# A change to a kernel

A Trainium2 kernel in raw Bass. Each change is traced through the code before it is run; then its result is given, and at the end why.

## The inputs

From the reference program:

~~~python
kernel_name = 'mk_metaformer_d2_conv_nhwc512_r4_e36d92'
~~~

The reference program's inputs, by name, type and shape:

~~~text
x: float32 [8, 32, 64, 128]
L0_conv_w1r: float32 [32, 32, 32, 32]
L0_conv_w1i: float32 [32, 32, 32, 32]
L0_conv_w2r: float32 [32, 32, 32, 32]
L0_conv_w2i: float32 [32, 32, 32, 32]
L1_conv_lin_w: float32 [4, 128, 128]
L1_conv_lin_b: float32 [4, 128]
L1_conv_bn_g: float32 [4, 128]
L1_conv_bn_b: float32 [4, 128]
L1_conv_bn_m: float32 [4, 128]
L1_conv_bn_v: float32 [4, 128]
L1_ffn_Wg: float32 [128, 8]
L1_ffn_bg: float32 [8]
L1_ffn_W1: float32 [8, 128, 512]
L1_ffn_b1: float32 [8, 512]
L1_ffn_W2: float32 [8, 256, 128]
L1_ffn_b2: float32 [8, 128]
~~~

## The kernel

This version passes the check below. Parts that the changes do not touch are left out, as marked.

~~~python
from contextlib import ExitStack
import numpy as np
import concourse.bass as bass
from concourse import mybir
F32 = mybir.dt.float32
F32R = mybir.dt.float32r
BF16 = mybir.dt.bfloat16
I32 = mybir.dt.int32
U32 = mybir.dt.uint32
ALU = mybir.AluOpType
ACT = mybir.ActivationFunctionType
AXX = mybir.AxisListType.X
P = 128
B, H, W, C = 8, 32, 64, 128
# ... lines 15 to 37 left out
NP2 = HP // 2
# ... lines 39 to 85 left out
def build(nc, t, out):
    with ExitStack() as ctx:
# ... lines 88 to 94 left out
        ident = sb("ident", [P, P])
# ... lines 96 to 100 left out
        mixed = spectral_conv(nc, t, sb, pb, sem, x_sb, ident, minus_half, routing, par_rows, s_par)
        routing.allocate(sb)
        with ExitStack() as a:
            weights = synthesis_and_weights(nc, t, sb, pb, sem, ident, minus_half, a, mixed, par_rows, s_par, routing)
            opcode_and_spikes(nc, t, sb, pb, sem, x_sb, ident, minus_half, weights, slots, routing)
        experts(nc, t, sb, pb, sem, x_sb, ident, slots, routing, out)
# ... lines 107 to 122 left out
        self.orders = kept[:, 0:8].rearrange("p a f -> p (a f)").rearrange("p (b h r m) -> p b h r m", b=B, h=HP, r=2)
# ... lines 124 to 164 left out
def spectral_conv(nc, t, sb, pb, sem, x_sb, ident, minus_half, routing, par_rows, s_par):
    coef = nc.dram_tensor("coefficients", [H, L, M // MQ, MQ * RB], F32, kind="Internal").ap()
    mixed = nc.dram_tensor("mixed", [2, L2, P, M // 4 * 16], F32, kind="Internal").ap()
    with ExitStack() as both:
# ... lines 169 to 172 left out
        with ExitStack() as a:
# ... lines 174 to 203 left out
            with nc.Block() as block:
                @block.sync
                def _(sp):
                    sp.dma_start(ident[:, :], t["identity"]).then_inc(s_const, 16)
# ... lines 208 to 264 left out
                def _(pe):
# ... lines 266 to 270 left out
                    for pair in range(B // 2):
                        for k in range(2):
                            g0 = (pair * 2 + k) * G
                            def transposes(g):
                                pe.wait_ge(s_yT, g0 + g + 1)
                                for q in range(G):
                                    ins = nc.tensor.transpose(ps_t[:, g % 2, q * P:(q + 1) * P],
                                                              x_sb[:, (pair * 2 + k) * HP + g * G + q, 0:C], ident[:, :])
# ... lines 279 to 439 left out
def synthesis_and_weights(nc, t, sb, pb, sem, ident, minus_half, keep, mixed, par_rows, s_par, routing):
# ... lines 441 to 444 left out
    einv = sb("einv", [P, 2 * C], at=keep)
    orders = routing.orders.rearrange("p b h r (m j) -> p m r b h j", j=4)
    with ExitStack() as a:
# ... lines 448 to 476 left out
        with nc.Block() as block:
            @block.sync
            def _(sp):
                sp.dma_start(lw[:, :, :], t["L1_conv_lin_w"].rearrange("i d c -> d i c")).then_inc(s_load, 16)
                sp.dma_start(psyn[:, :, :], t["legendre_synthesis"].rearrange("p (m q) -> p m q", m=M)).then_inc(s_psyn, 16)
                sp.dma_start(einv[:, :], t["fourier_inverse"]).then_inc(s_einv, 16)
# ... lines 483 to 527 left out
            def _(pe):
                pe.wait_ge(s_par, 80)
                nc.tensor.transpose(ps_p[:, :], par_rows[:, :], ident[0:20, 0:20]).then_inc(s_pt, 1)
                pe.wait_ge(s_scaled, 1)
                for i in range(4):
                    nc.tensor.transpose(ps_w[:, i * C:(i + 1) * C], lw[:, i, :], ident[:, :])
                for i in range(4):
                    ins = nc.tensor.transpose(ps_b[:, i * C:(i + 1) * C], bpart[:, i, :], ident[:, :])
# ... lines 536 to 547 left out
    return wqkv, wo, bias, ones, einv, s_einv
def opcode_and_spikes(nc, t, sb, pb, sem, x_sb, ident, minus_half, weights, slots, routing):
    wqkv, wo, bias, ones, einv, s_einv = weights
# ... lines 551 to 556 left out
    with ExitStack() as a:
# ... lines 558 to 584 left out
        ps_kv = pb("ps_kv", [P, 2, G * C], at=a)
        ps_o = pb("ps_o", [P, 512], at=a)
        ps_y = pb("ps_y2", [P, 512], at=a)
# ... lines 588 to 593 left out
        before = sb("before", [P, P], BF16, at=a)
# ... lines 595 to 629 left out
        s_ca = sem("c_added")
# ... lines 631 to 669 left out
        s_kvm = sem("e_key_values_masked")
# ... lines 671 to 674 left out
        s_y = sem("e_output_projected")
        s_sgy = sem("e_output_signs")
# ... lines 677 to 688 left out
        def grid_bank(u):
            return (ps_o if u % 2 == 0 else ps_y)[:, :]
        def orders_turned(pe, i, g):
            need(pe, s_chT, (i - 1) * 2 + g + 1)
            for q in range(G):
                ins = nc.tensor.transpose(ps_kv[:, g, q * P:(q + 1) * P],
                                          h_sb[:, g * G + q, 2 * i:2 * i + 2].rearrange("p h r m -> p (h r m)"), ident[:, :])
            ins.then_inc(s_ct, 1)
        def orders_copied(act, i, g):
            act.wait_ge(s_ct, i * 2 + g + 1)
            need(act, s_cg, ((i - 1) * 2 + g) * 2 + 2)
            nc.scalar.activation(hT[:, g, :], ps_kv[:, g, :], ACT.Copy).then_inc(s_chT, 1)
        def grid(pe, i, g):
            pe.wait_ge(s_chT, i * 2 + g + 1)
            for h in range(2):
                u = (i * 2 + g) * 2 + h
                need(pe, s_ca, u - 1)
                for q in range(2):
                    at = (h * 2 + q) * P
                    ins = nc.tensor.matmul(grid_bank(u)[:, q * 2 * C:(q + 1) * 2 * C], hT[:, g, at:at + P], einv[:, :],
                                           start=True, stop=True)
                ins.then_inc(s_cg, 1)
        def grid_added(dve, i):
            for n in range(4):
# ... lines 713 to 715 left out
                nc.vector.tensor_tensor(rows, rows, grid_bank(u).rearrange("p (b j c) -> p b j c", b=2, j=2), ALU.add).then_inc(s_ca, 1)
        def statistics(dve, n):
            finish_statistics(dve, n, grid_rows(dve, n), None)
        def grid_rows(dve, n):
            return RowStatistics(nc, st, tile(n), lambda q: dve.wait_ge(s_ca, n * 4 + 4) if q == 0 else None)
# ... lines 721 to 828 left out
            assert chain.n == START_LINKS, chain.n
        def route_turned_over(dve, v):
            chain = Chain(dve, s_rspot, v * PLACE_LINKS + START_LINKS)
            wide = lambda x: x.unsqueeze(1).broadcast_to([P, NT, PAIRS])
            nc.vector.scalar_tensor_tensor(base[:, 0:1], upto[:, 1, 15 + PAIRS:], float(P), base[:, 0:1], ALU.mult, ALU.add)
            nc.vector.scalar_tensor_tensor(end[:, 0, :], fresh[:, :], float(P), start[:, :], ALU.mult, ALU.add)
            nc.vector.tensor_tensor(back[:, :], opened[:, :], start[:, :], ALU.subtract)
            chain.link(nc.vector.tensor_tensor(place[:, 0], ps_rank[:, 0:NT * PAIRS].rearrange("p (q e) -> p q e", e=PAIRS),
                                               wide(fill[:, :]), ALU.add))
            nc.vector.scalar_tensor_tensor(fill[:, :], fresh[:, :], -float(P), filled[:, :], ALU.mult, ALU.add)
            chain.link(nc.vector.scalar_tensor_tensor(place[:, 1], place[:, 0], 0.0, wide(back[:, :]), ALU.is_lt, ALU.mult))
            assert chain.n + START_LINKS == HALF_LINKS, chain.n
        def route_place(dve, v):
            chain = Chain(dve, s_rspot, v * PLACE_LINKS + HALF_LINKS)
            wide = lambda x: x.unsqueeze(1).broadcast_to([P, NT, PAIRS])
            chain.link(nc.vector.tensor_tensor(place[:, 0], place[:, 0], wide(start[:, :]), ALU.add))
            chain.link(nc.vector.tensor_tensor(place[:, 0], place[:, 0], place[:, 1], ALU.add))
            chain.link(nc.vector.tensor_tensor(place[:, 0], place[:, 0], chosen[:, 0:NT, :], ALU.mult))
            dve.sem_inc(s_ranked, 1)
            nc.vector.tensor_tensor(end[:, 1, :], end[:, 0, :], opened[:, :], ALU.subtract)
            chain.link(nc.vector.tensor_reduce(spot[:, :], place[:, 0], AXX, ALU.add))
            chain.link(nc.vector.scalar_tensor_tensor(end[:, 1, :], fresh[:, :], 0.0, end[:, 1, :], ALU.is_gt, ALU.mult))
            nc.vector.tensor_copy(routing.pos[:, bass.ds(v * NT, NT)], spot[:, :]).then_inc(s_placed, 1)
            chain.link(nc.vector.tensor_tensor(opened[:, :], opened[:, :], end[:, 1, :], ALU.add))
            assert chain.n + HALF_LINKS == PLACE_LINKS, chain.n
        def weights_folded(dve):
            dve.wait_ge(routing.s_raw, 160)
            dve.wait_ge(routing.s_last, 64)
            for k in range(4):
                nc.vector.tensor_tensor(routing.raw[0:C - 1, k], routing.raw[0:C - 1, k], routing.last[:, k], ALU.subtract).then_inc(s_folded, 1)
        def weights_rest(dve):
            for k in range(4):
                dve.wait_ge(s_wh, k + 1)
                nc.vector.tensor_tensor(routing.lower[:, k], routing.raw[:, k], routing.upper[:, k].bitcast(F32), ALU.subtract).then_inc(s_wl, 1)
        def weights_upper(act):
            for k in range(4):
                act.wait_ge(s_folded, k + 1)
                nc.scalar.activation(routing.upper[:, k], routing.raw[:, k], ACT.Copy).then_inc(s_wh, 1)
        def projected(dve, w, b):
            k = w * B + b
            dve.wait_ge(s_sq, k + 1)
            if b < LAST:
                state = ps_q[:, :, 0:3 * C]
                nc.vector.scalar_tensor_tensor(state, sig_q[:, b % 2], 0.0, state, ALU.is_le, ALU.mult).then_inc(s_rq, 1)
            need(dve, s_o, k - B + 1)
            nc.vector.tensor_scalar(spk[:, b], sig_q[:, b % 2], 0.0, None, ALU.max).then_inc(s_spk, 1)
        def masked(dve, w, bp):
            n = w * 4 + bp
            dve.wait_ge(s_kv, n + 1)
            need(dve, s_o, 2 * n - 2)
            for ip in range(2):
                ins = nc.vector.scalar_tensor_tensor(kvm[:, bp % 2, ip], ps_kv[:, ip], float(4 ** bp), mask[:, :], ALU.mult, ALU.mult)
            ins.then_inc(s_kvm, 1)
        def attended(dve, w, b):
            k = w * B + b
            dve.wait_ge(s_sgo, k + 1)
            if b < LAST:
                state = ps_o[:, 0:2 * P]
                nc.vector.scalar_tensor_tensor(state, sig_o[:, b % 2], 0.0, state, ALU.is_le, ALU.mult).then_inc(s_ro, 1)
            need(dve, s_y, k - 1)
            nc.vector.tensor_scalar(so[:, b % 2], sig_o[:, b % 2], 0.0, float(2 ** b), ALU.max, ALU.mult).then_inc(s_so, 1)
        def output(dve, w, b):
            if b < LAST:
                dve.wait_ge(s_sgy, w * B + b + 1)
                state = ps_y[:, 0:2 * C]
                nc.vector.scalar_tensor_tensor(state, sig_y[:, b % 2], 0.0, state, ALU.is_le, ALU.mult).then_inc(s_ryr, 1)
        def add_into(out, lhs, rhs, first):
            return nc.tensor.matmul(out, lhs, rhs, start=first, stop=True, skip_group_check=True)
        def project(pe, w, b):
            k = w * B + b
            if b % 2 == 0:
                pe.wait_ge(s_zT, w * G + b // 2 + 1)
            if b:
                pe.wait_ge(s_rq, w * LAST + b)
            else:
                need(pe, s_sq, k)
            for j in range(2):
                q, dst = 2 * b + j, ps_q[:, j]
                add_into(dst[:, 0:P], wqkv[:, 0:C], zT[:, q, :], b == 0)
                add_into(dst[:, 0:P], bias[:, 0:C], ones[:, b, :], False)
# ... lines 909 to 914 stand in the diff
            for n in range(4):
                b, j = 2 * bp + n // 2, n % 2
                for ip in range(2):
                    rows = slice(64 * ip, 64 * ip + 64)
                    ins = nc.tensor.matmul(ps_kv[:, ip, n * C:(n + 1) * C], spk[rows, b, j, C:2 * C],
                                           spk[rows, b, j, 2 * C:3 * C], start=True, stop=True)
            ins.then_inc(s_kv, 1)
        def attend(pe, w, b):
            pe.wait_ge(s_kvm, w * 4 + b // 2 + 1)
            if b:
                pe.wait_ge(s_ro, w * LAST + b)
            else:
                need(pe, s_sgo, w * B)
            for j in range(2):
                for ip in range(2):
                    n = (b % 2) * 2 + j
                    ins = add_into(ps_o[:, j * P + ip * 64:j * P + ip * 64 + 64],
                                   kvm[:, (b // 2) % 2, ip, n * C:(n + 1) * C],
                                   spk[:, b, j, ip * 64:ip * 64 + 64], b + j + ip == 0)
            ins.then_inc(s_o, 1)
        def project_out(pe, w, b):
            pe.wait_ge(s_so, w * B + b + 1)
            if b:
                pe.wait_ge(s_ryr, w * LAST + b)
            else:
                need(pe, s_sgy, w * B)
            for j in range(2):
                dst = ps_y[:, j * C:(j + 1) * C]
                for n in range(3):
                    add_into(dst, so[:, b % 2, j * P:(j + 1) * P], wo[:, n, :], b + j + n == 0)
                ins = add_into(dst, ones[:, b, :], bias[:, 3 * C:4 * C], False)
            ins.then_inc(s_y, 1)
        def turn(pe, w, g):
            pe.wait_ge(s_z, w * G + g + 1)
            need(pe, s_zT, w * G + g)
            if g == 0:
                need(pe, s_rz, (w - 3) * G + 3)
            for q in range(G):
                ins = nc.tensor.transpose(ps_t[:, 0, q * P:(q + 1) * P], z[:, g * G + q, :], ident[:, :])
            ins.then_inc(s_tr, 1)
        def route_turn(pe, v, g):
            pe.wait_ge(s_ry, v * G + g + 1)
            if g == 0:
                pe.wait_ge(s_zT, min(v + 3, NP2) * G)
                need(pe, s_rz, v * G - 1)
            elif g == 1:
                need(pe, s_ranked, v)
            else:
                pe.wait_ge(s_rz, v * G + g - 1)
            for q in range(G):
                ins = nc.tensor.transpose(ps_t[:, g % 2, q * P:(q + 1) * P], r_y[:, g * G + q, :], ident[:, :])
            ins.then_inc(s_rt, 1)
        def route_logits(pe, v):
            pe.wait_ge(s_rz, v * G + 4)
            for q in range(NT):
                ins = nc.tensor.matmul(ps_log[:, q * E:(q + 1) * E], rT[:, q, :], wg[:, :], start=True, stop=True)
            ins.then_inc(s_lg, 1)
        def route_rank(pe, v):
            pe.wait_ge(s_ch, v + 1)
            nc.tensor.matmul(ps_rank, before[:, :], chosen[:, :, :].rearrange("p q e -> p (q e)"), start=True, stop=False)
            for d in range(1, NT + 1):
                ins = nc.tensor.matmul(ps_rank[:, d * PAIRS:], every[:, :],
                                       chosen[:, 0:NT + 1 - d, :].rearrange("p q e -> p (q e)"), start=False, stop=(d == NT))
            ins.then_inc(s_rk, 1)
        def scatter(pool, w, q0, q1):
            if q0 == 0:
                pool.wait_ge(s_placed, w + 1)
                pool.wait_ge(s_paid, w + 1)
                if w == 0:
                    pool.wait_ge(routing.s_clear, 16 * 4)
            for q in range(q0, q1):
                routing.scatter(nc, slots, x_sb, w, q)
        def add_output(pool, w, b):
            pool.wait_ge(s_sy, w * B + b + 1)
            rows = xv[:, b, w, :, :]
            nc.gpsimd.tensor_tensor(rows, rows, sy[:, b % 2], ALU.add).then_inc(s_x, 1)
        def gap_of(pool, v):
            pool.wait_ge(s_ch, v + 1)
            nc.gpsimd.tensor_tensor(gap[:, :], top[:, 1], top[:, 0], ALU.subtract).then_inc(s_gap, 1)
        SHARE_LINKS, POWER_LINKS = 5, 3
# ... lines 995 to 1083 left out
        def sign_attended(act, w, b):
# ... lines 1085 to 1087 left out
            nc.scalar.activation(sig_o[:, b % 2], ps_o[:, 0:2 * P], ACT.Sign, bias=under_one[:, 0:1], scale=2.0 ** (1 - b)).then_inc(s_sgo, 1)
        def sign_output(act, w, b):
# ... lines 1090 to 1093 left out
            nc.scalar.activation(sig_y[:, b % 2], ps_y[:, 0:2 * C], ACT.Sign, bias=under_one[:, 0:1], scale=2.0 ** -b).then_inc(s_sgy, 1)
# ... lines 1095 to 1099 left out
        with nc.Block() as block:
# ... lines 1101 to 1277 left out
                        u_rows(act, n, 0, 10)
                    if b == 0 and r >= 1:
                        exponential(act, r - 1)
                    if b == 1 and n < NP2:
                        u_rows(act, n, 10, NT)
                        x_rows(act, n, 0, 4)
                    if b == 2 and n < NP2:
                        x_rows(act, n, 4, 13)
                    if b == 3 and n < NP2:
                        x_rows(act, n, 13, NT)
                    if b == 3 and r >= 0:
                        route_rows(act, r, 0)
                    if b == 4 and r >= 0:
                        route_rows(act, r, 1)
                        route_major(act, r, 0)
                        route_rows(act, r, 2)
                        route_major(act, r, 1)
                    if b == 5 and r >= 0:
                        route_rows(act, r, 3)
                        route_major(act, r, 2)
                        route_major(act, r, 3)
                    if b == 6 and n < NP2:
                        z_rows(act, n, 0)
                        z_rows(act, n, 1)
                    if b == LAST and n < NP2:
                        z_rows(act, n, 2)
                        major(act, n, 0)
                        z_rows(act, n, 3)
                for i in range(NP2 + 1):
                    for b in range(B):
                        k = (i - 1) * B + b
                        if k >= 0:
                            sign_attended(act, i - 1, b)
                        if k >= 1:
                            sign_output(act, *divmod(k - 1, B))
                        if i < NP2:
                            sign_projected(act, i, b)
                        if k >= 1:
                            spike_output(act, *divmod(k - 1, B))
                        behind(i, b)
                sign_output(act, NP2 - 1, LAST)
                spike_output(act, NP2 - 1, LAST)
                exponential(act, NP2 - 2)
                for g in range(G):
                    route_rows(act, NP2 - 1, g)
                for g in range(G):
                    route_major(act, NP2 - 1, g)
                weights_upper(act)
                exponential(act, NP2 - 1)
            @block.tensor
            def _(pe):
                pe.wait_ge(s_einv, 16)
                for i in range(NP2):
                    for g in range(2):
                        orders_turned(pe, i, g)
                    for g in range(2):
                        grid(pe, i, g)
                pe.wait_ge(s_set, 1)
                turn(pe, 0, 0)
                def beside(i, b):
                    n, r = i + 1, i - 2
                    if b == 0 and r >= 1:
                        route_rank(pe, r - 1)
                    if b in (0, 1, 2) and i < NP2:
                        turn(pe, i, b + 1)
                    if b in (4, 5) and r >= 0:
                        route_turn(pe, r, 2 * b - 8)
                        route_turn(pe, r, 2 * b - 7)
                    if b == 6 and r >= 0:
                        route_logits(pe, r)
                    if b == LAST and n < NP2:
                        turn(pe, n, 0)
                for i in range(NP2 + 1):
                    for b in range(B):
                        k = (i - 1) * B + b
                        if k == 0:
                            pe.wait_ge(s_ca, 4 * NP2)
                        if k >= 0:
                            attend(pe, i - 1, b)
                        if k >= 1:
# ... lines 1358 to 1363 stand in the diff
                            key_values(pe, i, b // 2 - 2)
                        beside(i, b)
                project_out(pe, NP2 - 1, LAST)
                route_rank(pe, NP2 - 2)
                for g in range(G):
                    route_turn(pe, NP2 - 1, g)
                route_logits(pe, NP2 - 1)
                route_rank(pe, NP2 - 1)
def experts(nc, t, sb, pb, sem, x_sb, ident, slots, routing, out):
    STEPS, SLOTS, RES = 3 * G, 3, 6
    TURNS = SLOT_TILES // STEPS
    SPARE = SLOT_TILES - USED_TILES
    out_rows = out.rearrange("b h w c -> (b h w) c")
    slot_rows = slots.rearrange("(g q p) c -> p g q c", q=G, p=P)
    with ExitStack() as a:
        upper_w, lower_w = routing.upper, routing.lower
        raw, bp = routing.raw, routing.bias
        table = sb("table", [1, SLOT_TILES, 2], I32, at=a)
        pay = sb("pay", [P, SLOTS, G, XW], at=a)
        index = sb("index", [P, SLOTS, G], U32, at=a)
        u = sb("u_rows", [P, SLOTS, G * P], at=a)
        uTh = sb("uTh", [P, SLOTS, G * P], F32R, at=a)
        uTl = sb("uTl", [P, SLOTS, G * P], F32R, at=a)
        sil = sb("sil", [P, 2, 2, DFF], at=a)
        act_rows = sb("act_rows", [P, 2, 2, DFF], at=a)
        aT = sb("aT", [P, 2, 2 * DFF], at=a)
        part = sb("part", [P, G, C], at=a)
        res = sb("res", [P, RES, C], at=a)
        ps_h = pb("ps_h", [P, 2, 2, 2 * DFF], at=a)
        ps_a = pb("ps_a", [P, 2 * DFF], at=a)
        ps_u = pb("ps_u", [P, G * P], at=a)
        ps_y = pb("ps_y3", [P, 2, 512], at=a)
        s_ones = sem("f_ones_set")
        s_table = sem("f_table_loaded")
        s_in = [sem(f"slot_rows_{k}") for k in range(SLOTS)]
        s_beat = sem("f_beat")
        s_prep = sem("slot_normalised")
        s_turn = sem("slot_transposed")
        s_uh = sem("slot_upper")
        s_ul = sem("slot_rest")
        s_h = sem("slot_hidden")
        s_sil = sem("slot_silu")
        s_act = sem("slot_gated")
        s_at = sem("slot_gated_transposed")
        s_ac = sem("slot_gated_copied")
        s_y = sem("slot_expert_out")
        s_bias_a = sem("slot_first_bias_added")
        s_bias_b = sem("slot_second_bias_added")
        s_part = sem("slot_first_added")
        s_o = sem("slot_result")
        s_out = [sem(f"result_scattered_{k}") for k in range(RES)]
        def need(eng, s, value):
            if not isinstance(value, int) or value > 0:
                eng.wait_ge(s, value)
        def one(at):
            return slice(at, at + 1) if isinstance(at, int) else bass.ds(at, 1)
        with nc.Block() as block:
            @block.sync
            def _(sp):
                def load(i, m):
                    g = i * SLOTS + m
                    need(sp, s_o, (g - 2) * G)
                    sp.dma_start(pay[:, m:m + 1], slot_rows[:, one(g)]).then_inc(s_in[m], 16)
                sp.wait_ge(routing.s_sc, NTILES * 16)
                sp.dma_start(table[:, :, :], slots.rearrange("(t p) c -> p t c", p=P)[0:1, :, OFFA:OFFB + 1].bitcast(I32))\
                    .then_inc(s_table, 16)
                for m in range(SLOTS):
                    load(0, m)
                with sp.Fori(1, TURNS) as i:
                    for m in range(SLOTS):
                        load(i, m)
                for k in range(RES):
                    sp.wait_ge(s_out[k], (USED_TILES - k + RES - 1) // RES * 16)
            @block.gpsimd
            def _(pool):
                def prepare(i, m):
                    g = i * SLOTS + m
                    pool.wait_ge(s_in[m], i * 16 + 16)
                    need(pool, s_turn, g - 2)
                    for q in range(G):
                        n = (m - SLOTS) * G + q
                        need(pool, s_out[n % RES], (i * (STEPS // RES) + n // RES + 1) * 16)
                    pool.sem_inc(s_beat, 1)
                    for q in range(G):
# ... lines 1448 to 1471 left out
            def _(dve):
# ... lines 1473 to 1495 left out
                def first_part(i, m):
# ... lines 1497 to 1499 left out
                    nc.vector.scalar_tensor_tensor(part[:, m % G, :], ps_y[:, k, 0:C], row[:, WA:WA + 1], part[:, m % G, :],
                                                   ALU.mult, ALU.add).then_inc(s_part, 1)
                def result(i, m):
# ... lines 1503 to 1505 left out
                    nc.vector.scalar_tensor_tensor(res[:, m % RES, :], ps_y[:, k, C:2 * C], row[:, WB:WB + 1], part[:, m % G, :],
# ... lines 1507 to 1562 left out
            def _(pe):
                def transposes(i, m):
# ... lines 1565 to 1567 left out
                    for q in range(G):
                        ins = nc.tensor.transpose(ps_u[:, q * P:(q + 1) * P], u[:, m, q * P:(q + 1) * P], ident[:, :])
# ... lines 1570 to 1586 left out
                def turn_gated(n, k):
                    pe.wait_ge(s_act, n + 1)
                    need(pe, s_ac, n)
                    for h in range(4):
                        ins = nc.tensor.transpose(ps_a[:, h * P:(h + 1) * P], act_rows[:, k, h // 2, (h % 2) * P:(h % 2 + 1) * P],
                                                  ident[:, :])
                    ins.then_inc(s_at, 1)
                def expert_out(n, k, at):
                    pe.wait_ge(s_ac, n + 1)
                    need(pe, s_o, n - 1)
                    for e in range(2):
                        dst, col = ps_y[:, k, e * C:(e + 1) * C], bass.ds(at[e], C)
# ... lines 1599 to 1658 left out
~~~

## The check

Each version is built for the chip and then run in the instruction-level simulator with its race detector on. The run must end, and the outputs must be finite and agree with the reference within bounds. A version can fail by a data race, a semaphore race, a deadlock, NaN or inf, wrong values, a read of memory that it has not written, or a refusal by the build. The simulator fills memory that was never written with NaN and refuses most reads of bytes that still belong to an earlier tile.

## Change 1, to the kernel above

~~~diff
--- before.py
+++ after.py
@@ -909,6 +909,17 @@
                 add_into(dst[:, P:3 * P], zT[:, q, :], wqkv[:, C:3 * C], False)
                 ins = add_into(dst[:, P:3 * P], ones[:, b, :], bias[:, C:3 * C], False)
             ins.then_inc(s_qkv, 1)
+        def keep_busy(pe, w, b):
+            def idle_product(bank):
+                nc.tensor.matmul(bank[:, 0:2 * C], ident[:, :], einv[:, :], start=True, stop=True)
+            if w == 0:
+                if b == 0:
+                    pe.wait_ge(s_ca, 4 * NP2)
+                idle_product(ps_o)
+                idle_product(ps_y)
+            else:
+                pe.wait_ge(s_kvm, w * 4 + b // 2 - 2)
+                idle_product(ps_kv[:, 0])
         def key_values(pe, w, bp):
             pe.wait_ge(s_spk, w * B + 2 * bp + 2)
             need(pe, s_kvm, w * 4 + bp)
@@ -1358,6 +1369,8 @@
                             project_out(pe, *divmod(k - 1, B))
                         if i < NP2:
                             project(pe, i, b)
+                        if i < NP2:
+                            keep_busy(pe, i, b)
                         if b in (1, 3) and i:
                             key_values(pe, i - 1, b // 2 + 2)
                         if b in (5, 7) and i < NP2:
~~~

### Trace

1. The diff, hunk by hunk.
   - Hunk 1 adds `keep_busy(pe, w, b)`. Its `idle_product` multiplies `ident[:, :]` by `einv[:, :]` into columns 0:256 of a bank, with `start=True, stop=True` and no increment. For w == 0 the targets are `ps_o` and `ps_y`, behind `pe.wait_ge(s_ca, 4 * NP2)` at b == 0. For w > 0 the target is `ps_kv[:, 0]`, behind `s_kvm >= w * 4 + b // 2 - 2`.
   - Hunk 2 calls it on the PE queue for i < NP2, after `project(pe, i, b)` and before `key_values` and `beside`.

2. Operands. `einv` is `sb("einv", [P, 2 * C], at=keep)`, and `keep` is the outer ExitStack, still open around `opcode_and_spikes`. Its bytes come from `sp.dma_start(einv[:, :], ...)`, and the PE block opens with `pe.wait_ge(s_einv, 16)`. `ident` is already the transposes' identity operand. Both are [128, …] SBUF operands in fp32 (`ident`'s and `einv`'s `sb` calls name no other type). The output is 256 fp32, which is 1 KiB of a 2 KiB bank. `grid` issues the same shape with the same `einv`. The names `ps_o`, `ps_y`, `ps_kv` and `s_kvm` are all in the enclosing function, so the operands are legal and written.

3. w == 0, banks `ps_o` and `ps_y`. Who else touches them at i = 0? `grid_added` on DVE reads `grid_bank(u)`, and each add increments `s_ca`. There are four adds per i, so 4 * NP2 is the full count and every read is complete. `attend` and `project_out` first run for k >= 0 and k >= 1, that is, from i = 1. ACT reads of these banks are `sign_attended` and `sign_output`, called under the same k conditions; DVE's `attended` waits on `s_sgo`, which `sign_attended` raises, and DVE's `output` on `s_sgy`, which `sign_output` raises. For b = 1..7 there is no further wait, and none is needed while only PE writes the two banks.

4. Could the early `s_ca` wait hang? It formerly stood at k == 0, which is i = 1. All `grid` calls precede the loop. The last has u = 4*NP2 - 1 and needs `s_ca >= 4*NP2 - 2`, so DVE is already inside its last `grid_added`, at n = 2. The two remaining adds follow in that same loop of four, and their products are already issued with `ins.then_inc(s_cg, 1)`. Their wait lines are left out, but the adds consume only those grid results and existing rows. No later PE instruction is visible as a condition, so no cycle shows.

5. Do idle products damage accumulation in `ps_o` or `ps_y`? A start matmul clears the bits of the whole bank and then sets them on the written columns, by the Trainium skill's PSUM page. Afterwards columns 0:256 hold set bits and identity results. `attend(0, 0)` then has `b + j + ip == 0` true on its first matmul, which clears the bank again; the other three slices find clear bits and overwrite. `project_out` does the same with `b + j + n == 0`. The leftover values are replaced before `sign_attended` or `sign_output` reads them.

6. w >= 1, `ps_kv` bank 0. PE `key_values` calls in iteration i have numbers n = 4i-2 at b = 1, 4i-1 at b = 3, 4i at b = 5 and 4i+1 at b = 7. DVE `masked` reads the product of n and raises `s_kvm` to n + 1. An idle product must wait for the latest preceding n + 1. For i = 1:
   - b = 0 and 1: the latest is n = 1 (from i = 0, b = 7). Needed 2; the code waits for 4 + 0 - 2 = 2.
   - b = 2 and 3: the latest is n = 2. Needed 3; waits for 3.
   - b = 4 and 5: the latest is n = 3. Needed 4; waits for 4.
   - b = 6 and 7: the latest is n = 4. Needed 5; waits for 5.

   For i = 4 the series is 14, 14, 15, 15, 16, 16, 17, 17 against needs of the same values. For i = 7 (if NP2 is 8) it is 26 through 29, again equal. Each idle write follows the reads.

7. `masked` issues two reads and increments only on ip = 1, whereas the idle product targets ip = 0. Is the ip = 0 read finished when the count arrives? VectorE is a strict FIFO, and the skill's VectorE page says the next op does not start until the pipe empties. The ip = 0 read thus precedes the increment.

8. Does an idle product overwrite a product still wanted? `key_values` comes after `keep_busy` in the same b, and the next idle product waits for that product's `masked`. Its four matmuls per ip all have `start=True`, rewriting all 512 columns, and matmuls complete in program order, so idle data never reaches `masked`.

9. Can the `s_kvm` waits hang? They come earlier than the passing waits: n = 4i-2 is demanded at b = 2, formerly by `key_values` at b = 3. `masked(w, bp)` needs `s_kv >= n + 1` and `s_o >= 2n - 2`. For n = 4i-2 the latter is 8i-6, reached by `attend(i-1, 1)`, issued already. For n = 4i (awaited at b = 6) it is 8i-2, reached by `attend(i-1, 5)`. For n = 4i-3 (awaited at b = 0) it is 8i-8, reached in the previous iteration. All direct conditions precede the wait.

10. The DVE order of the loop is left out. If `masked` stood a whole step late, behind `attended` or `projected` of the next b, or behind a result of `beside` of the same b, a cycle would exist. Placement in the b of its `key_values`, or in the following b behind that b's own attend and project work, is served, since `keep_busy` follows both.

11. Could `ps_log` or `ps_rank` alias these banks? Their allocations are left out. `route_turn` with g == 1 needs `s_ranked`, which suggests the `ps_t` bank, not these. Group checks: the targets' earlier groups all ended with `stop=True`.

12. Weighing. The riskiest access is `idle_product(ps_kv[:, 0])` against `masked`; `pe.wait_ge(s_kvm, w * 4 + b // 2 - 2)` closes it exactly at every b. The residual risk is a deadlock through the unseen DVE order. A pass is the forecast.

Verdict before the run: it passes the check (chance of passing: 83 in 100).

### Result

The version passed the check. It also gave the right result on a Trainium2 chip.

## Why change 1 passed

A near version failed with a data race:

~~~text
PsumBankConflict: PSUM bank conflict (core 0): PE WRITE(ps_y2) and the earlier Activation READ(ps_y2) both use PSUM bank 5, partitions 0-31, and nothing orders them: the earlier instruction is Activation instruction #260 and engine PE is only synchronized with Activation instructions through #247.
Prior Instruction I-5482 : ACT Activation wait:S[e_output_projected]>=1 out=[dt.bfloat16@sig_y_set:[[512, 128], [1, 256]]] in=[dt.float32@ps_y2_set:[[512, 128], [1, 256]], dt.float32@under_one_set:[[1, 128], [1, 1]], 1, 0] func=ActivationFunctionType.Sign  update:S[e_output_signs]++1
[cut]
~~~

From that version to this one:

~~~diff
--- before.py
+++ after.py
@@ -911,8 +911,14 @@
             ins.then_inc(s_qkv, 1)
         def keep_busy(pe, w, b):
-            if w == 0 and b == 0:
-                pe.wait_ge(s_ca, 4 * NP2)
-            for n in range(2 if w == 0 else 1):
-                nc.tensor.matmul((ps_o if n else ps_y)[:, 256:512], ident[:, :], einv[:, :], start=True, stop=True)
+            def idle_product(bank):
+                nc.tensor.matmul(bank[:, 0:2 * C], ident[:, :], einv[:, :], start=True, stop=True)
+            if w == 0:
+                if b == 0:
+                    pe.wait_ge(s_ca, 4 * NP2)
+                idle_product(ps_o)
+                idle_product(ps_y)
+            else:
+                pe.wait_ge(s_kvm, w * 4 + b // 2 - 2)
+                idle_product(ps_kv[:, 0])
         def key_values(pe, w, bp):
             pe.wait_ge(s_spk, w * B + 2 * bp + 2)
@@ -1364,10 +1370,10 @@
                         if i < NP2:
                             project(pe, i, b)
+                        if i < NP2:
+                            keep_busy(pe, i, b)
                         if b in (1, 3) and i:
                             key_values(pe, i - 1, b // 2 + 2)
                         if b in (5, 7) and i < NP2:
                             key_values(pe, i, b // 2 - 2)
-                        if i < NP2:
-                            keep_busy(pe, i, b)
                         beside(i, b)
                 project_out(pe, NP2 - 1, LAST)
~~~

The place most easily broken is an idle write into a bank that another engine is still reading. For w >= 1 the target is `ps_kv[:, 0]`, which `masked` reads. `pe.wait_ge(s_kvm, w * 4 + b // 2 - 2)` keeps it right: for w = 1 it asks 2, 2, 3, 3, 4, 4, 5, 5, exactly the count after the last product issued. That fits only because the call stands before `key_values`; after it, at b = 1, the wait would miss the product just written. For w == 0 the `s_ca` wait covers DVE's adds, and no Sign read of `ps_o` or `ps_y` comes before i = 1.

The near version wrote `(ps_o if n else ps_y)[:, 256:512]`, so for w >= 1 it wrote `ps_y` with no wait on `s_sgy`. The message names PE WRITE(ps_y2) against an Activation Sign waiting for `e_output_projected` >= 1, which is `sign_output(0, 0)`; the PE write is likely the idle product of w = 1, b = 1, the first write to `ps_y` after `project_out(0, 0)`, with only `project(1, 1)` and `key_values(0, 2)` between them. Sign reads columns 0:256, so the columns are disjoint. By the PSUM page the rule is bank × quadrant, not address.

That page also says `start=True` clears the whole bank's written bits, so the running sum in `ps_y` would likely be lost as well (not run).

The trace in hindsight. The forecast was right. Step 6 decided it, with steps 3 and 8: the recounted waits 2 to 5 for i = 1, 14 to 17 for i = 4 and 26 to 29 for i = 7 match `w * 4 + b // 2 - 2`. Step 9's counts 8i-6, 8i-2 and 8i-8 also recount.

Step 7 is too strong: "the next op does not start until the pipe empties". The VectorE page adds that a next op that is not held starts earlier. Its conclusion rests on the strict FIFO, and the checker raised no conflict there.

Step 4 (wait lines of `grid_added`) and step 10 (DVE order) rested on left-out lines; the pass settles both against a deadlock. Step 11's `ps_t` remark was a guess; the run reported no conflict from such sharing.

To carry over. When filler matmuls are added to a PSUM bank, check every other engine's access to that bank and quadrant even at disjoint columns, and recount the wait at the exact call position. Check too that no open accumulation in the bank loses its written bits to `start=True`.
